# A change to a kernel

A Trainium2 kernel in raw Bass. Each change is traced through the code before it is run; then its result is given, and at the end why.

## The inputs

From the reference program:

~~~python
kernel_name = 'mk_sandwich_d1_jaxref_r8_0d0db9'
~~~

The reference program's inputs, by name, type and shape:

~~~text
L0_attn_x: float32 [4, 1024, 128]
L0_attn_segment_pos: int32 [8, 512]
L0_attn_a_param: float32 [128]
L0_attn_ig_w: float32 [8, 16, 16]
L0_attn_ig_b: float32 [8, 16]
L0_attn_ag_w: float32 [8, 16, 16]
L0_attn_ag_b: float32 [8, 16]
L0_ffn_gate_w: float32 [8, 128]
L0_ffn_expert_bias: float32 [8]
L0_ffn_w_up: float32 [8, 176, 128]
L0_ffn_w_down: float32 [8, 128, 176]
L0_ffn_shared_w_up: float32 [176, 128]
L0_ffn_shared_w_down: float32 [128, 176]
~~~

## The kernel

This version passes the check below. Parts that the changes do not touch are left out, as marked.

~~~python
from contextlib import ExitStack
import concourse.bass as bass
from concourse import mybir
ALU = mybir.AluOpType
ACT = mybir.ActivationFunctionType
AX = mybir.AxisListType
F32 = mybir.dt.float32
BF16 = mybir.dt.bfloat16
I32 = mybir.dt.int32
P = 128
LN_EPS = 1e-5
MULT_FLOOR = 1e-7
# ... lines 13 to 16 left out
NEWTON_STEPS = 3
NEWTON_OPS = 3 * NEWTON_STEPS + 3
def sandwich_kernel(nc, x, a_param, ig_w, ig_b, ag_w, ag_b, gate_w, expert_bias,
                    w_up, w_down, shared_up, shared_down, out):
    B, T, D = x.shape
    H, BW, _ = ig_w.shape
    E, HID, _ = w_up.shape
    TOK = B * T
    NT = TOK // P
    GT = 4
    GW = GT * P
    NG = TOK // GW
    GPB = NG // B
    HT = E * HID // P
    SH = HID // 2
    NUP = HT + 2
    assert D == P and E * HID % P == 0 and NG == B * GPB and T == GPB * GW
    DOWN = []
    for j in range(HT):
        for e in range(E):
            lo, hi = max(0, e * HID - j * P), min(P, (e + 1) * HID - j * P)
            if lo < hi:
                DOWN.append((j, e, lo, hi))
    NBLK = len(DOWN)
    CHUNKS = [(0, 3), (3, 6), (6, 9), (9, HT)]
    POOL_SQ = (1, 3, 5, 7, HT, HT + 1)
    NPOOL = len(POOL_SQ)
    NPOOL_E = sum(k < HT for k in POOL_SQ)
    NROUTER = 17
    NLN = 5
# ... lines 47 to 53 stand in the diff
        def sb(name, shape, dt=F32):
            return ctx.enter_context(nc.sbuf_tensor(name, shape, dt))
        def ps(name, shape, dt=F32):
            return ctx.enter_context(nc.psum_tensor(name, shape, dt))
        def sem(name):
            return ctx.enter_context(nc.semaphore(name))
        psT = ps("psT", [P, GT, P])
        psF = ps("psF", [P, 512])
        psU = ps("psU", [P, 2, 512])
        psZ = ps("psZ", [P, 2, E, P])
        logits = psF[:, P:2 * P].rearrange("p (t e) -> p t e", t=GT)[:, :, 0:E]
# ... lines 65 to 68 left out
        gate_nat = sb("gate_nat", [E, P])
        gateT = sb("gateT", [P, E])
        ebias = sb("ebias", [P, E])
        rank = sb("rank", [P, E])
# ... lines 73 to 75 left out
        wup_nat = sb("wup_nat", [P, HT, P])
        wdn_nat = sb("wdn_nat", [P, E * HID])
        sup_nat = sb("sup_nat", [SH, 2, P])
        sdn_nat = sb("sdn_nat", [P, HID])
        wupT = sb("wupT", [P, HT, P], BF16)
# ... lines 81 to 83 left out
        x_tok = sb("x_tok", [P, NT, P])
        xn_tok = sb("xn_tok", [P, 2, GT, P])
        xn3_tok = sb("xn3_tok", [P, 2, GT, P])
# ... lines 87 to 93 left out
        x3T = sb("x3T", [P, 2, GW])
        x3b = sb("x3b", [P, 2, GW], BF16)
        gb = sb("gb", [P, 2, HT, GW], BF16)
        hs = sb("hs", [SH, 2, 2, GW])
        zs = sb("zs", [P, 2, E, P], BF16)
# ... lines 99 to 103 left out
        rstd = sb("rstd", [P, 4, NT])
# ... lines 105 to 109 left out
        er = sb("er", [P, 2, GT, E])
        rt = sb("rt", [P, 12, GT, E])
        rm = sb("rm", [P, 4, GT])
        w2 = sb("w2", [P, NT, E])
# ... lines 114 to 119 left out
        s_wrt = sem("s_wrt")
# ... lines 121 to 124 left out
        s_id = sem("s_id")
        s_idb = sem("s_idb")
        s_const = sem("s_const")
        s_rank = sem("s_rank")
        s_sp = sem("s_sp")
        s_spd = sem("s_spd")
# ... lines 131 to 137 stand in the diff
        s_ln = sem("s_ln")
        s_st = [sem(f"s_st{k}") for k in range(4)]
        s_r = [sem(f"s_r{k}") for k in range(4)]
        s_nm = [sem(f"s_nm{k}") for k in range(4)]
        s_xn0 = sem("s_xn0")
        s_xn = sem("s_xn")
        s_xn3 = sem("s_xn3")
# ... lines 145 to 159 left out
        s_hp = sem("s_hp")
        s_x2 = sem("s_x2")
        s_x3p = sem("s_x3p")
        s_x3 = sem("s_x3")
        s_x3b = sem("s_x3b")
        s_rt = sem("s_rlog")
        s_er = sem("s_er")
        s_w = sem("s_w")
        s_up = sem("s_up")
        s_relu = sem("s_relu")
        s_sqd = sem("s_sqd")
        s_sqp = sem("s_sqp")
# ... lines 172 to 174 left out
        s_fe = sem("s_fe")
        s_y = sem("s_y")
        s_kk = sem("s_kk")
        s_wgb = sem("s_wgb")
        s_o2 = sem("s_o2")
        s_out = [sem(f"s_out{k}") for k in range(2)]
        block = ctx.enter_context(nc.Block())
        def tiles(g):
# ... lines 183 to 193 stand in the diff
                sp.dma_start(x_tok[:, tiles(g), :], x_dram[:, tiles(g), :]).then_inc(s_x[g], 16)
            sp.dma_start(wup_nat[:, :, :], w_up.rearrange("e h d -> (e h) d").rearrange("(j p) d -> p j d", p=P)
                         ).then_inc(s_wup, 16)
            sp.dma_start(wdn_nat[:, :].rearrange("d (e h) -> d e h", e=E), w_down.rearrange("e d h -> d e h")
                         ).then_inc(s_wdn, 16)
            sp.dma_start(sup_nat[:, :, :], shared_up.rearrange("(c p) d -> p c d", p=SH)).then_inc(s_wsh, 16)
            sp.dma_start(sdn_nat[:, :], shared_down).then_inc(s_wsh, 16)
            sp.dma_start(gate_nat[:, :], gate_w).then_inc(s_wrt, 16)
            sp.dma_start(ebias[:, :], expert_bias.rearrange("(o e) -> o e", o=1).broadcast_to([P, E])
                         ).then_inc(s_wrt, 16)
# ... lines 204 to 209 left out
        def _(pool):
# ... lines 211 to 221 left out
            for e in range(E):
                nc.gpsimd.memset(rank[:, e:e + 1], float(E - e)).then_inc(s_rank, 1)
            def normalise(k, g, dst, done):
                pool.wait_ge(s_nm[k], g + 1)
                for i in range(GT):
                    t = g * GT + i
                    last = nc.gpsimd.tensor_scalar(dst[:, g % 2, i, :], x_tok[:, t, :], rstd[:, k, t:t + 1],
                                                   nmr[:, k, t:t + 1], ALU.mult, ALU.add)
                last.then_inc(done, 1)
            def gate_input(g):
                pool.wait_ge(s_u, g + 1)
                pool.wait_ge(s_m, g + 1)
                nc.gpsimd.tensor_tensor(gx[:, g, :], gx[:, g, :], mu[:, g, :], ALU.mult).then_inc(s_n, 1)
            def log_ratio(b):
                pool.wait_ge(s_L, b + 1)
                nc.gpsimd.tensor_tensor(qs[:, b, 1:T], Ls[:, 1:T], Ls[:, 0:T - 1], ALU.subtract).then_inc(s_lq, 1)
            for g in range(1, NG):
                if g == NLN:
                    for gg in range(GPB):
                        gate_input(gg)
                if g >= 2:
                    pool.wait_ge(s_xp, g - 1)
                normalise(0, g, xn_tok, s_xn)
            def zero_rows():
                pool.wait_ge(s_we, len(PREP))
                for n, (j, e, lo, hi) in enumerate(DOWN):
                    if lo > 0:
                        nc.gpsimd.affine_select(out=wdT[:, n, :], in_=wdT[:, n, :], compare_op=ALU.is_ge, fill=0.0,
                                                base=-lo, pattern=[[0, P]], channel_multiplier=1).then_inc(s_wm, 1)
# ... lines 251 to 269 stand in the diff
                            pool.wait_ge(s_relu, NUP * e + k + 1)
                            v = gb[:, e % 2, k, :] if k < HT else hs[:, e % 2, k - HT, :]
                            nc.gpsimd.tensor_tensor(v, v, v, ALU.mult).then_inc(s_sqp, 1)
                    if i == 3 and d >= 0:
                        pool.wait_ge(s_y, d + 1)
                        if d >= 2:
                            pool.wait_ge(s_out[d % 2], 16 * (d // 2))
                        nc.gpsimd.tensor_tensor(ob[:, d % 2, :, :], fs[:, d % 2, :, :], x_tok[:, tiles(d), :],
                                                ALU.add).then_inc(s_o2, 1)
        @block.scalar
        def _(act):
            nc.scalar.preload_act_table_set("natural_log_exp_and_others")
# ... lines 282 to 287 left out
            def inv_std(k, g):
# ... lines 289 to 292 left out
                nc.scalar.activation(rstd[:, k, tiles(g)], lnv[:, k, tiles(g)], ACT.Exp,
                                     scale=-0.5).then_inc(s_r[k], 1)
            def evacuate(n):
                kind, lo, hi = PREP[n]
                act.wait_ge(s_wt, n + 1)
                src = psW
                if kind == "up":
                    nc.scalar.copy(wupT[:, lo:hi, :], src[:, 0:hi - lo, :]).then_inc(s_we, 1)
                elif kind == "down":
                    for m, (j, e, _, _) in enumerate(DOWN):
                        if lo <= j < hi:
                            last = nc.scalar.copy(wdT[:, m, :], src[:, j - lo, :])
                    last.then_inc(s_we, 1)
                else:
                    nc.scalar.copy(supT[:, :, :], src[:, 0:2, 0:SH])
                    nc.scalar.copy(sdnT[:, :, :], src[0:SH, 2:4, :])
                    nc.scalar.copy(gateT[:, :], src[:, 0, SH:SH + E]).then_inc(s_we, 1)
# ... lines 310 to 328 left out
            def gates(g):
                if 2 <= g + 1 < NG:
                    copy_xT(g + 1)
                act.wait_ge(s_z, g + 1)
                zx = psZ[:, g % 2, 0:4, :].rearrange("p e d -> p (e d)")
                za = psZ[:, g % 2, 4:8, :].rearrange("p e d -> p (e d)")
                nc.scalar.activation(laf[:, g, :], za, ACT.Tanh, bias=agb, scale=0.5).then_inc(s_ta, 1)
                nc.scalar.activation(gx[:, g, :], zx, ACT.Tanh, bias=igb, scale=0.5).then_inc(s_t, 1)
                act.wait_ge(s_ta, g + 1)
                nc.scalar.activation(mu[:, g, :], laf[:, g, :], ACT.Exp, bias=sp8, scale=sp8).then_inc(s_a2, 1)
            def multiplier(g):
                act.wait_ge(s_ym, g + 1)
                nc.scalar.activation(mu[:, g, :], mu[:, g, :], ACT.Ln, scale=-0.25).then_inc(s_lnm, 1)
                act.wait_ge(s_lnm, g + 1 - GPB)
                nc.scalar.activation(mu[:, g, :], mu[:, g, :], ACT.Exp, scale=0.5).then_inc(s_m, 1)
            def ratio(b):
                act.wait_ge(s_lq, b + 1)
                nc.scalar.activation(qs[:, b, 1:T], qs[:, b, 1:T], ACT.Exp).then_inc(s_q, 1)
            def relu(g, k):
                n = NUP * g + k
                act.wait_ge(s_up, n + 1)
                if g >= 2 and k == 0:
                    act.wait_ge(s_down, GT * (g - 1))
                if g >= 2 and k == HT:
                    act.wait_ge(s_f, GT * (g - 1))
                if k < HT:
                    nc.scalar.activation(gb[:, g % 2, k, :], psU[:, n % 2, :], ACT.Relu).then_inc(s_relu, 1)
                else:
                    nc.scalar.activation(hs[:, g % 2, k - HT, :], psU[0:SH, n % 2, :], ACT.Relu).then_inc(s_relu, 1)
            def copy_x3(c):
                act.wait_ge(s_x3p, c + 1)
                if c >= 2:
                    act.wait_ge(s_up, NUP * (c - 1))
                flat = psT[:, :, :].rearrange("p t d -> p (t d)")
                nc.scalar.copy(x3T[:, c % 2, :], flat).then_inc(s_x3, 1)
                nc.scalar.copy(x3b[:, c % 2, :], flat).then_inc(s_x3b, 1)
            for g in range(GPB):
                gates(g)
                evacuate(g)
            nc.scalar.preload_act_table_set("sqrt_and_others")
            for g in range(GPB):
                act.wait_ge(s_ym, g + 1)
# ... lines 371 to 403 stand in the diff
                        u = t - 1
                        act.wait_ge(s_f, u + 1)
                        if u >= 2 * GT and u % GT == 0:
# ... lines 407 to 419 stand in the diff
                        for ii in range(GT):
                            u = d * GT + ii
                            v = fs[:, d % 2, ii, :]
                            last = nc.scalar.activation(v, v, ACT.Identity, bias=kk[:, u:u + 1],
                                                        scale=rstd[:, 3, u:u + 1])
                        last.then_inc(s_y, 1)
        @block.tensor
        def _(pe):
            def prepare(n):
                kind, lo, hi = PREP[n]
                if n >= 1:
                    pe.wait_ge(s_we, n)
                dst = psW
                if kind == "up":
                    pe.wait_ge(s_wup, 16)
                    for j in range(lo, hi):
                        last = nc.tensor.transpose(dst[:, j - lo, :], wup_nat[:, j, :], ident[:, :])
                elif kind == "down":
                    pe.wait_ge(s_wdn, 16)
                    for j in range(lo, hi):
                        last = nc.tensor.transpose(dst[:, j - lo, :], wdn_nat[:, j * P:(j + 1) * P], ident[:, :])
                else:
                    pe.wait_ge(s_wsh, 32)
                    pe.wait_ge(s_wrt, 32)
                    for c in range(2):
                        nc.tensor.transpose(dst[:, c, 0:SH], sup_nat[:, c, :], ident[0:SH, 0:SH])
                        nc.tensor.transpose(dst[0:SH, 2 + c, :], sdn_nat[:, c * SH:(c + 1) * SH], ident[:, :])
                    last = nc.tensor.transpose(dst[:, 0, SH:SH + E], gate_nat[:, :], ident[0:E, 0:E])
                last.then_inc(s_wt, 1)
            def gates(g):
                pe.wait_ge(s_xT, g + 1)
                if g >= 2:
                    pe.wait_ge(s_t, g - 1)
                nc.tensor.matmul(psZ[:, g % 2, 0:4, :].rearrange("p e d -> p (e d)"), wgx[:, :], xT[:, g, :],
                                 start=True, stop=True)
                nc.tensor.matmul(psZ[:, g % 2, 4:8, :].rearrange("p e d -> p (e d)"), wga[:, :], xT[:, g, :],
                                 start=True, stop=True).then_inc(s_z, 1)
            def transpose_x(g):
                pe.wait_ge(s_xn if g else s_xn0, max(g, 1))
                if g >= 2:
                    pe.wait_ge(s_xT, g - 1)
                for i in range(GT):
                    last = nc.tensor.transpose(psU[:, g % 2, i * P:(i + 1) * P], xn_tok[:, g % 2, i, :], ident[:, :])
                last.then_inc(s_xp, 1)
# ... lines 464 to 471 left out
            def up(g, k):
                n = NUP * g + k
                if n == 0:
                    pe.wait_ge(s_we, PREP.index(("up", 8, HT)) + 1)
                if k == 0:
                    pe.wait_ge(s_x3b, g + 1)
                if n >= 2:
                    pe.wait_ge(s_relu, n - 1)
                else:
                    pe.wait_ge(s_xT, NG)
                if k < HT:
                    nc.tensor.matmul(psU[:, n % 2, :], wupT[:, k, :], x3b[:, g % 2, :],
                                     start=True, stop=True).then_inc(s_up, 1)
                else:
                    nc.tensor.matmul(psU[0:SH, n % 2, :], supT[:, k - HT, :], x3T[:, g % 2, :],
                                     start=True, stop=True).then_inc(s_up, 1)
            def down(t):
                g, i = divmod(t, GT)
                if i == 0:
                    pe.wait_ge(s_sqd, (HT - NPOOL_E) * (g + 1))
                    pe.wait_ge(s_sqp, NPOOL * g + NPOOL_E)
# ... lines 493 to 496 left out
                if t == 0:
                    pe.wait_ge(s_wm, n_masked)
                    pe.wait_ge(s_we, len(PREP))
                m = 0
                started = set()
                while m < NBLK:
# ... lines 503 to 505 left out
                    last = nc.tensor.matmul(psZ[:, t % 2, e:e + c, :].rearrange("p e d -> p (e d)"),
                                            gb[:, g % 2, j, i * P:(i + 1) * P],
                                            wdT[:, m:m + c, :].rearrange("p e d -> p (e d)"),
                                            start=e // 4 not in started, stop=m + c == NBLK, skip_group_check=True)
                    started.add(e // 4)
                    m += c
                last.then_inc(s_down, 1)
            def total(t):
                g, i = divmod(t, GT)
                if i == 0:
                    pe.wait_ge(s_sqp, NPOOL * (g + 1))
                if i == GT - 1:
                    pe.wait_ge(s_er, min(g + 3, NG))
                pe.wait_ge(s_zs, t + 1)
                if t >= 1:
                    pe.wait_ge(s_fe, t)
                for e in range(E):
                    nc.tensor.matmul(psF[:, 0:P], identb[:, :], zs[:, t % 2, e, :], start=e == 0, stop=False)
                for c in range(2):
                    last = nc.tensor.matmul(psF[:, 0:P], hs[:, g % 2, c, i * P:(i + 1) * P], sdnT[:, c, :],
                                            start=False, stop=c == 1)
# ... lines 527 to 564 stand in the diff
                        up(e, k)
                    if 0 <= t < NT:
                        down(t)
# ... lines 568 to 574 stand in the diff
                    if i > 0:
# ... lines 576 to 598 stand in the diff
                last.then_inc(s_dv, 1)
                stc[0] += 1
            def aggregate(k, g):
                dve.wait_ge(s_dv, stc[0])
                for i in range(GT):
                    last = nc.vector.bn_aggr(mv[:, k, g * GT + i, :], st[:, g * GT + i, :])
                last.then_inc(s_st[k], 1)
            def statistics(k, g, src):
                bn(k, g, src)
                aggregate(k, g)
            def neg_mean(k, g):
                dve.wait_ge(s_r[k], g + 1)
                return nc.vector.scalar_tensor_tensor(out=nmr[:, k, tiles(g)], in0=mv[:, k, tiles(g), 0], scalar=-1.0,
                                                      in1=rstd[:, k, tiles(g)], op0=ALU.mult, op1=ALU.mult
                                                      ).then_inc(s_nm[k], 1)
            def normalise(k, g, dst):
                for i in range(GT):
                    t = g * GT + i
                    last = nc.vector.tensor_scalar(dst[:, g % 2, i, :], x_tok[:, t, :], rstd[:, k, t:t + 1],
                                                   nmr[:, k, t:t + 1], ALU.mult, ALU.add)
                return last
# ... lines 620 to 626 left out
            def rsqrt_step(k, lo, hi, n):
                w = slice(lo * GT, hi * GT)
                v, y, r = vn[:, k, w], yn[:, k, w], rn[:, k, w]
                ts, stt = nc.vector.tensor_scalar, nc.vector.scalar_tensor_tensor
                scale = (-0.5) ** NEWTON_STEPS
                m, part = divmod(n - 2, 3)
                if n == 0:
# ... lines 634 to 640 stand in the diff
                    if part == 0:
                        ins = stt(out=r, in0=y, scalar=0.25 ** m, in1=y, op0=ALU.mult, op1=ALU.mult)
                    if part == 1:
                        ins = nc.vector.tensor_tensor(r, r, v, ALU.mult)
                    if part == 2:
                        ins = stt(out=y, in0=r, scalar=3.0, in1=y, op0=ALU.subtract, op1=ALU.mult)
                if n == 2 + 3 * NEWTON_STEPS:
                    ts(rstd[:, k, w], y, scale, None, ALU.mult).then_inc(s_r[k], hi - lo)
# ... lines 649 to 661 stand in the diff
                for n, w in enumerate((wgx, wga)):
                    nc.vector.tensor_tensor(w[:, :].rearrange("p (h j) -> p h j", h=H),
                                            gw_nat[:, n, :].unsqueeze(1).broadcast_to([P, H, BW]),
                                            head[:, :].unsqueeze(2).broadcast_to([P, H, BW]), ALU.mult
                                            ).then_inc(s_wgb, 1)
                nc.vector.tensor_scalar(igb, igb, 0.5, None, ALU.mult).then_inc(s_spd, 1)
                nc.vector.tensor_scalar(agb, agb, 0.5, None, ALU.mult).then_inc(s_spd, 1)
                dve.wait_ge(s_sp, 3)
                nc.vector.scalar_tensor_tensor(out=spt[:, 4:5], in0=apar, scalar=0.0, in1=spt[:, 3:4],
                                               op0=ALU.max, op1=ALU.add).then_inc(s_spd, 1)
                dve.wait_ge(s_spd, 3)
                nc.vector.tensor_scalar(sp4, spt[:, 4:5], -RGLRU_C / 2, None, ALU.mult).then_inc(s_spd, 1)
                nc.vector.tensor_scalar(sp8, spt[:, 4:5], -RGLRU_C, None, ALU.mult).then_inc(s_spd, 1)
            for g in range(NG):
                dve.wait_ge(s_x[g], 16)
                statistics(0, g, lambda i: x_tok[:, g * GT + i, :])
                if 1 <= g <= NLN:
                    neg_mean(0, g - 1)
                if g == 1:
                    dve.wait_ge(s_nm[0], 1)
                    normalise(0, 0, xn_tok).then_inc(s_xn0, 1)
                if g == 2:
                    gate_constants()
            def prefix(b):
                dve.wait_ge(s_la, GPB * (b + 1))
                if b >= 1:
                    dve.wait_ge(s_lq, b)
                nc.vector.tensor_tensor_scan(Ls[:, 1:T], la[:, b, 0:T - 1], zeroc.broadcast_to([P, T - 1]),
                                             -LN_PREFIX_FLOOR, ALU.add, ALU.max).then_inc(s_L, 1)
            dve.wait_ge(s_spd, 5)
            def log_ratio(b):
                dve.wait_ge(s_L, b + 1)
                nc.vector.tensor_tensor(qs[:, b, 1:T], Ls[:, 1:T], Ls[:, 0:T - 1], ALU.subtract).then_inc(s_lq, 1)
            def gate_product(g, n):
                if n == 0:
                    dve.wait_ge(s_t, g + 1)
                    nc.vector.scalar_tensor_tensor(out=gx[:, g, :], in0=gx[:, g, :], scalar=1.0, in1=xT[:, g, :],
                                                   op0=ALU.add, op1=ALU.mult).then_inc(s_u, 1)
                if n == 1:
                    dve.wait_ge(s_a2, g + 1)
                    nc.vector.tensor_scalar(mu[:, g, :], mu[:, g, :], 1.0, -MULT_FLOOR, ALU.subtract,
                                            ALU.min).then_inc(s_ym, 1)
                if n == 2:
                    nc.vector.tensor_scalar(laf[:, g, :], laf[:, g, :], sp4, sp4, ALU.mult, ALU.add).then_inc(s_la, 1)
            def scan(c):
                b, half = divmod(c, GPB)
                dve.wait_ge(s_q, b + 1)
                dve.wait_ge(s_n, c + 1)
                if half:
                    dve.wait_ge(s_h, c)
                if c >= 2:
                    dve.wait_ge(s_hp, c - 1)
                nc.vector.tensor_tensor_scan(hT[:, c % 2, :], qs[:, b, half * GW:(half + 1) * GW], gx[:, c, :],
                                             hT[:, (c - 1) % 2, GW - 1:GW] if half else 0.0,
                                             ALU.mult, ALU.add).then_inc(s_h, 1)
            def square(e, k):
                dve.wait_ge(s_relu, NUP * e + k + 1)
                v = gb[:, e % 2, k, :]
                nc.vector.tensor_tensor(v, v, v, ALU.mult).then_inc(s_sqd, 1)
            def router(g, n):
                def R(n):
                    return rt[:, n, :, :]
                def over_e(v):
                    return v.unsqueeze(2).broadcast_to([P, GT, E])
                def over_t(v):
                    return v.unsqueeze(1).broadcast_to([P, GT, E])
                tt = nc.vector.tensor_tensor
                if n == 0:
                    dve.wait_ge(s_er, g + 1)
                    ins = nc.vector.tensor_scalar(R(0), er[:, g % 2, :, :], 1.0, None, ALU.add)
                else:
                    dve.wait_ge(s_rv, (NROUTER - 1) * g + n)
                if n == 1:
                    ins = nc.vector.reciprocal(R(1), R(0))
                if n == 2:
                    ins = tt(R(2), R(1), over_t(ebias[:, :]), ALU.add)
                pick, m = divmod(n - 3, 6)
                src, key, hot = 2 + 4 * pick, 3 + 4 * pick, 5 + 4 * pick
                if 3 <= n <= 13:
                    if m == 0:
                        ins = nc.vector.tensor_reduce(rm[:, 2 * pick, :], R(src), AX.X, ALU.max)
                    if m == 1:
                        ins = tt(R(key), R(src), over_e(rm[:, 2 * pick, :]), ALU.is_equal)
                    if m == 2:
                        ins = tt(R(key + 1), R(key), over_t(rank[:, :]), ALU.mult)
                    if m == 3:
                        ins = nc.vector.tensor_reduce(rm[:, 2 * pick + 1, :], R(key + 1), AX.X, ALU.max)
                    if m == 4:
                        ins = tt(R(hot), R(key + 1), over_e(rm[:, 2 * pick + 1, :]), ALU.is_equal)
                    if m == 5:
                        ins = nc.vector.scalar_tensor_tensor(out=R(6), in0=R(5), scalar=-3e38, in1=R(2),
                                                             op0=ALU.mult, op1=ALU.add)
                if n == 14:
                    ins = tt(R(10), R(5), R(9), ALU.add)
                if n == 15:
                    ins = tt(R(11), R(10), R(1), ALU.mult)
                if n == 16:
                    ins = tt(w2[:, tiles(g), :], R(11), R(11), ALU.mult)
# ... lines 760 to 770 stand in the diff
                rsqrt_step(0, NLN, NG, n)
# ... lines 772 to 782 stand in the diff
                            break
                    if i == 3 and c + 1 < NG:
                        scan(c + 1)
                    if i == 0 and c < NG:
                        dve.wait_ge(s_hp, c + 1)
# ... lines 788 to 808 stand in the diff
                        if i == 0:
                            dve.wait_ge(s_w, g + 1)
                        if t >= 2:
                            dve.wait_ge(s_f, t - 1)
                        nc.vector.tensor_tensor(zs[:, t % 2, :, :], psZ[:, t % 2, :, :],
                                                w2[:, t, :].unsqueeze(2).broadcast_to([P, E, P]),
                                                ALU.mult).then_inc(s_zs, 1)
                    if i == 3:
                        for e, k in ups_of(g, i):
                            if k not in POOL_SQ:
                                square(e, k)
                    if i == 1 and c < NG:
                        dve.wait_ge(s_x2, c + 1)
# ... lines 822 to 835 stand in the diff
                        ins = nc.vector.bn_stats(st[:, u, :], fs[:, (u // GT) % 2, u % GT, :])
                        if u % GT == GT - 1:
                            ins.then_inc(s_dv, 1)
                            stc[0] += 1
                            route()
                            aggregate(3, d)
                    if i == 2 and d >= 0:
                        neg_mean(3, d)
                        route()
                        dve.wait_ge(s_nm[3], d + 1)
                        nc.vector.tensor_tensor(kk[:, tiles(d)], nmr[:, 1, tiles(d)], nmr[:, 3, tiles(d)],
                                                ALU.add).then_inc(s_kk, 1)
                    route()
                    for e, k in ups_of(g, i):
                        if i < 3 and k not in POOL_SQ:
                            square(e, k)
                            route()
                    for n in steps:
                        router(g + 1, n)
# ... lines 855 to 873 left out
~~~

## The check

Each version is built for the chip and then run in the instruction-level simulator with its race detector on. The run must end, and the outputs must be finite and agree with the reference within bounds. A version can fail by a data race, a semaphore race, a deadlock, NaN or inf, wrong values, a read of memory that it has not written, or a refusal by the build. The simulator fills memory that was never written with NaN and refuses most reads of bytes that still belong to an earlier tile.

## Change 1, to the kernel above

~~~diff
--- before.py
+++ after.py
@@ -47,7 +47,7 @@
     ROUTE = [(0, 5), (5, 8), (8, 11), (11, NROUTER)]
     def ups_of(g, i):
         shared = [(g, HT), (g, HT + 1)] if i == 0 and 0 <= g < NG else []
-        return shared + [(g + 1, k) for k in range(*CHUNKS[i]) if 0 <= g + 1 < NG]
+        return shared + [(g + 1, k) for k in range(*CHUNKS[i]) if g + 1 < NG]
     x_dram = x.rearrange("b (c p) d -> p (b c) d", p=P)
     out_dram = out.rearrange("b (c p) d -> p (b c) d", p=P)
     with ExitStack() as ctx:
@@ -131,7 +131,7 @@
         s_wt = sem("s_wt")
         s_we = sem("s_we")
         s_wm = sem("s_wm")
-        s_nw = sem("s_nw")
+        s_nw = [sem(f"s_nw{k}") for k in range(3)]
         s_lnm = sem("s_lnm")
         s_dv = sem("s_dv")
         s_rv = sem("s_rv")
@@ -183,11 +183,8 @@
             return slice(g * GT, (g + 1) * GT)
         PREP = [("small", 0, 5), ("up", 0, 4), ("up", 4, 8), ("up", 8, HT), ("down", 0, 4), ("down", 4, 8),
                 ("down", 8, HT)]
+        FIRST_UPS = {NG - 2: range(0, 4), NG - 1: range(4, HT)}
         psW = psF[:, :].rearrange("p (t d) -> p t d", d=P)
-        def slot_group(g, i):
-            q = GPB + GT * (g + 2) + i
-            return q if g < 0 and q < NG else None
-        NB = GPB
         @block.sync
         def _(sp):
             for g in range(NG):
@@ -251,19 +248,27 @@
                     if hi < P:
                         nc.gpsimd.affine_select(out=wdT[:, n, :], in_=wdT[:, n, :], compare_op=ALU.is_ge, fill=0.0,
                                                 base=hi - 1, pattern=[[0, P]], channel_multiplier=-1).then_inc(s_wm, 1)
-            for g in range(-2, NG + 1):
+            def squares(g, lo, hi):
+                for k in POOL_SQ:
+                    if lo <= k < hi:
+                        pool.wait_ge(s_relu, NUP * g + k + 1)
+                        v = gb[:, g % 2, k, :] if k < HT else hs[:, g % 2, k - HT, :]
+                        nc.gpsimd.tensor_tensor(v, v, v, ALU.mult).then_inc(s_sqp, 1)
+            log_ratio(1)
+            squares(0, 0, 4)
+            zero_rows()
+            log_ratio(2)
+            squares(0, 4, HT)
+            gate_input(GPB)
+            log_ratio(3)
+            for g in range(NG + 1):
                 for i in range(GT):
                     c, d = g + 2, g - 1
                     if i == 2 and c < NG:
                         if c >= 2:
                             pool.wait_ge(s_x3p, c - 1)
                         normalise(2, c, xn3_tok, s_xn3)
-                    if g < 0 and i % GPB == 1 and (g, i) != (-2, 1):
-                        log_ratio((GPB + GT * (g + 2) + i - 2) // GPB)
-                    if (g, i) == (-1, 2):
-                        gate_input(GPB)
-                        zero_rows()
-                    if i == 1 and -1 < g and g + 3 < NG:
+                    if i == 1 and g + 3 < NG:
                         gate_input(g + 3)
                     for e, k in ups_of(g, i):
                         if k in POOL_SQ:
@@ -371,33 +376,40 @@
                 nc.scalar.activation(mu[:, g, :], mu[:, g, :], ACT.Sqrt, scale=-0.25).then_inc(s_m, 1)
             nc.scalar.preload_act_table_set("exp_and_others")
             ratio(0)
-            for g in range(-2, NG + 1):
+            def exp_logits(c):
+                act.wait_ge(s_rt, c + 1)
+                if c >= 2:
+                    act.wait_ge(s_w, c - 1)
+                nc.scalar.activation(er[:, c % 2, :, :], logits, ACT.Exp, scale=-1.0).then_inc(s_er, 1)
+            for q in range(GPB, NG):
+                gates(q)
+                if 0 <= q - GPB - 2 < 2:
+                    copy_x3(q - GPB - 2)
+                if q < len(PREP):
+                    evacuate(q)
+                for k in FIRST_UPS.get(q, ()):
+                    relu(0, k)
+            exp_logits(0)
+            exp_logits(1)
+            nc.scalar.preload_act_table_set("natural_log_exp_and_others")
+            multiplier(GPB)
+            ratio(1)
+            for g in range(NG + 1):
                 for i in range(GT):
                     t = GT * g + i
                     c, d = g + 2, g - 1
-                    q = slot_group(g, i)
-                    if q is not None:
-                        gates(q)
-                    if i == 3 and g < 0:
-                        copy_x3(c)
-                    if q is not None and q < len(PREP):
-                        evacuate(q)
-                    if (g, i) == (-1, 2):
-                        nc.scalar.preload_act_table_set("natural_log_exp_and_others")
-                        ratio(1)
-                        multiplier(GPB)
-                    if i == 2 and NB <= c < NG:
+                    if i == 2 and c < NG:
                         inv_std(2, c)
                     if i == 2 and d >= 0:
                         inv_std(3, d)
                     ups = ups_of(g, i)
                     for e, k in ups[:2]:
                         relu(e, k)
-                    if i == 0 and NB <= c < NG:
+                    if i == 0 and c < NG:
                         inv_std(1, c)
                     for e, k in ups[2:]:
                         relu(e, k)
-                    if i == 3 and 0 <= g and c < NG:
+                    if i == 3 and c < NG:
                         copy_x3(c)
                         act.wait_ge(s_rt, c + 1)
                     if 1 <= t <= NT:
@@ -407,13 +419,8 @@
                             act.wait_ge(s_o2, u // GT - 1)
                         nc.scalar.copy(fs[:, (u // GT) % 2, u % GT, :], psF[:, 0:P]).then_inc(s_fe, 1)
                     if i == 3 and c < NG:
-                        act.wait_ge(s_rt, c + 1)
-                        if c >= 2:
-                            act.wait_ge(s_w, c - 1)
-                        nc.scalar.activation(er[:, c % 2, :, :], logits, ACT.Exp, scale=-1.0).then_inc(s_er, 1)
-                    if i == 0 and 0 <= g and g + 3 < NG:
-                        multiplier(g + 3)
-                    if i == 2 and g > 0 and c % 2 == 1 and (c + 1) // 2 < B:
+                        exp_logits(c)
+                    if i == 2 and c % 2 == 1 and (c + 1) // 2 < B:
                         ratio((c + 1) // 2)
                     if i == 3 and d >= 0:
                         act.wait_ge(s_kk, d + 1)
@@ -527,38 +534,54 @@
                 last.then_inc(s_f, 1)
             def transpose_x3(c):
                 pe.wait_ge(s_xn3, c + 1)
-                pe.wait_ge(s_x2, c + 1)
+                pe.wait_ge(s_x2, max(c + 1, 2))
+                if c == 1:
+                    pe.wait_ge(s_x3b, 1)
                 for ii in range(GT):
                     last = nc.tensor.transpose(psT[:, ii, :], xn3_tok[:, c % 2, ii, :], ident[:, :])
                 last.then_inc(s_x3p, 1)
             def transpose_h(c):
                 pe.wait_ge(s_h, c + 1)
-                if c >= 1:
+                if c == 1:
+                    pe.wait_ge(s_x2, 1)
+                if c >= 2:
                     pe.wait_ge(s_x3b, c)
                 for ii in range(GT):
                     last = nc.tensor.transpose(psT[:, ii, :], hT[:, c % 2, ii * P:(ii + 1) * P], ident[:, :])
                 last.then_inc(s_hp, 1)
+            def router_logits(c):
+                pe.wait_ge(s_x3, c + 1)
+                if c >= 1:
+                    pe.wait_ge(s_er, c)
+                if c >= 3:
+                    pe.wait_ge(s_fe, GT * (c - 2) + 2)
+                for ii in range(GT):
+                    last = nc.tensor.matmul(logits[:, ii, :], x3T[:, c % 2, ii * P:(ii + 1) * P],
+                                            gateT[:, :], start=True, stop=True)
+                last.then_inc(s_rt, 1)
             n_masked = sum((lo > 0) + (hi < P) for _, _, lo, hi in DOWN)
+            transpose_h(0)
+            for q in range(GPB, NG):
+                gates(q)
+                if q + 2 < NG:
+                    transpose_x(q + 2)
+                if 0 <= q - GPB - 2 < 2:
+                    transpose_x3(q - GPB - 2)
+                if q < len(PREP):
+                    prepare(q)
+                if q == GPB + 1:
+                    transpose_h(1)
+                for k in FIRST_UPS.get(q, ()):
+                    up(0, k)
+            pe.wait_ge(s_we, len(PREP))
+            router_logits(0)
+            router_logits(1)
             pe.wait_ge(s_idb, 1)
-            for g in range(-2, NG + 1):
+            transpose_h(2)
+            for g in range(NG + 1):
                 for i in range(GT):
                     t = GT * g + i
                     c = g + 2
-                    q = slot_group(g, i)
-                    if q is not None:
-                        gates(q)
-                        if q + 2 < NG:
-                            transpose_x(q + 2)
-                    if g < 0 and i == 3:
-                        transpose_x3(c)
-                    if q is not None and q < len(PREP):
-                        if q >= GPB + GT:
-                            pe.wait_ge(s_er, 1)
-                        prepare(q)
-                    if (g, i) == (-2, 0):
-                        transpose_h(0)
-                    if (g, i) == (-2, 3):
-                        transpose_h(1)
                     ups = ups_of(g, i)
                     early = 2 if i else 0
                     for e, k in ups[:early]:
@@ -568,7 +591,7 @@
                     if i == 0:
                         for e, k in ups:
                             up(e, k)
-                    if i == 3 and 0 <= g and c < NG:
+                    if i == 3 and c < NG:
                         transpose_x3(c)
                     if 1 <= t <= NT:
                         total(t - 1)
@@ -576,23 +599,13 @@
                         for e, k in ups[early:]:
                             up(e, k)
                     if i == 3 and c < NG:
-                        pe.wait_ge(s_x3, c + 1)
-                        if g < 0:
-                            pe.wait_ge(s_we, min(len(PREP), slot_group(-2, 3) + 1 if c == 0 else NG))
-                        if c >= 1:
-                            pe.wait_ge(s_er, c)
-                        if t >= 2:
-                            pe.wait_ge(s_fe, t - 1)
-                        for ii in range(GT):
-                            last = nc.tensor.matmul(logits[:, ii, :], x3T[:, c % 2, ii * P:(ii + 1) * P],
-                                                    gateT[:, :], start=True, stop=True)
-                        last.then_inc(s_rt, 1)
-                    if i == 3 and GPB <= c + 1 < NG:
+                        router_logits(c)
+                    if i == 3 and c + 1 < NG:
                         transpose_h(c + 1)
         @block.vector
         def _(dve):
             stc = [0]
-            newton = [0]
+            newton = [0, 0, 0]
             def bn(k, g, src):
                 for i in range(GT):
                     last = nc.vector.bn_stats(st[:, g * GT + i, :], src(i))
@@ -634,7 +647,7 @@
                     dve.wait_ge(s_st[k], hi)
                     ins = ts(v, mv[:, k, w, 1], 1.0, LN_EPS, ALU.mult, ALU.add)
                 else:
-                    dve.wait_ge(s_nw, newton[0])
+                    dve.wait_ge(s_nw[k], newton[k])
                 if n == 1:
                     ins = ts(y.bitcast(I32), v.bitcast(I32), -0.5, RSQRT_BITS, ALU.mult, ALU.add)
                 if 2 <= n < 2 + 3 * NEWTON_STEPS:
@@ -649,13 +662,8 @@
                     stt(out=nmr[:, k, w], in0=mv[:, k, w, 0], scalar=-scale, in1=y, op0=ALU.mult, op1=ALU.mult
                         ).then_inc(s_nm[k], hi - lo)
                 else:
-                    ins.then_inc(s_nw, 1)
-                    newton[0] += 1
-            def rsqrt(k, lo, hi, q=None):
-                for n in range(NEWTON_OPS):
-                    rsqrt_step(k, lo, hi, n)
-                    if q is not None and n % 3 == 2 and n < 9:
-                        gate_product(q, n // 3)
+                    ins.then_inc(s_nw[k], 1)
+                    newton[k] += 1
             def gate_constants():
                 dve.wait_ge(s_gates, 16 * 5)
                 dve.wait_ge(s_wg0, 3)
@@ -760,11 +768,24 @@
                     ins.then_inc(s_w, 1)
                 else:
                     ins.then_inc(s_rv, 1)
-            dve.wait_ge(s_rank, E)
-            dve.wait_ge(s_wrt, 32)
-            for g in range(GPB):
+            def add_residual(c):
+                for ii in range(GT):
+                    u = c * GT + ii
+                    last = nc.vector.scalar_tensor_tensor(out=x_tok[:, u, :], in0=psT[:, ii, :],
+                                                          scalar=rstd[:, 1, u:u + 1], in1=x_tok[:, u, :],
+                                                          op0=ALU.mult, op1=ALU.add)
+                last.then_inc(s_x2, 1)
+            def h_statistics(c):
+                dve.wait_ge(s_hp, c + 1)
+                statistics(1, c, lambda ii: psT[:, ii, :])
+            def x2_statistics(c):
+                dve.wait_ge(s_x2, c + 1)
+                statistics(2, c, lambda ii: x_tok[:, c * GT + ii, :])
+            def gate_products(g):
                 for n in range(3):
                     gate_product(g, n)
+            gate_products(0)
+            gate_products(1)
             prefix(0)
             log_ratio(0)
             for n in range(NEWTON_OPS // 2):
@@ -772,11 +793,54 @@
             scan(0)
             for n in range(NEWTON_OPS // 2, NEWTON_OPS):
                 rsqrt_step(0, NLN, NG, n)
-            for g in range(-2, NG + 1):
+            scan(1)
+            h_statistics(0)
+            for n in range(NEWTON_OPS):
+                rsqrt_step(1, 0, 1, n)
+            dve.wait_ge(s_r[1], 1)
+            add_residual(0)
+            x2_statistics(0)
+            h_statistics(1)
+            for n in range(NEWTON_OPS):
+                rsqrt_step(2, 0, 1, n)
+                rsqrt_step(1, 1, 2, n)
+            dve.wait_ge(s_nm[2], 1)
+            normalise(2, 0, xn3_tok).then_inc(s_xn3, 1)
+            dve.wait_ge(s_r[1], 2)
+            add_residual(1)
+            gate_product(2, 0)
+            x2_statistics(1)
+            for n in range(NEWTON_OPS):
+                rsqrt_step(2, 1, 2, n)
+                if n in (2, 4):
+                    gate_product(2, n // 2)
+                if n in (6, 8, 10):
+                    gate_product(3, n // 2 - 3)
+            dve.wait_ge(s_nm[2], 2)
+            normalise(2, 1, xn3_tok).then_inc(s_xn3, 1)
+            prefix(1)
+            gate_products(4)
+            gate_products(5)
+            for k in range(0, 4):
+                if k not in POOL_SQ:
+                    square(0, k)
+            prefix(2)
+            gate_products(6)
+            for k in range(4, HT):
+                if k not in POOL_SQ:
+                    square(0, k)
+            gate_products(7)
+            dve.wait_ge(s_rank, E)
+            dve.wait_ge(s_wrt, 32)
+            scan(2)
+            for n in range(NROUTER):
+                router(0, n)
+            prefix(3)
+            for g in range(NG + 1):
                 for i in range(GT):
                     t = GT * g + i
                     c, d = g + 2, g - 1
-                    steps = iter(range(*ROUTE[i]) if 0 <= g + 1 < NG else ())
+                    steps = iter(range(*ROUTE[i]) if g + 1 < NG else ())
                     def route():
                         for n in steps:
                             router(g + 1, n)
@@ -788,21 +852,11 @@
                         bn(1, c, lambda ii: psT[:, ii, :])
                         route()
                         aggregate(1, c)
-                        if c < NB:
-                            rsqrt(1, c, c + 1, None if g == -2 else slot_group(g, i) - 1)
-                    if i == 2 and NB <= c < NG:
+                    if i == 2 and c < NG:
                         neg_mean(2, c)
                     if i == 1 and c < NG:
-                        if c < NB:
-                            dve.wait_ge(s_r[1], c + 1)
-                        else:
-                            neg_mean(1, c)
-                        for ii in range(GT):
-                            u = c * GT + ii
-                            last = nc.vector.scalar_tensor_tensor(out=x_tok[:, u, :], in0=psT[:, ii, :],
-                                                                  scalar=rstd[:, 1, u:u + 1], in1=x_tok[:, u, :],
-                                                                  op0=ALU.mult, op1=ALU.add)
-                        last.then_inc(s_x2, 1)
+                        neg_mean(1, c)
+                        add_residual(c)
                         route()
                     if 0 <= t < NT:
                         dve.wait_ge(s_down, t + 1)
@@ -822,14 +876,7 @@
                         bn(2, c, lambda ii: x_tok[:, c * GT + ii, :])
                         route()
                         aggregate(2, c)
-                        if c < NB:
-                            rsqrt(2, c, c + 1, slot_group(g, i) - 1)
                     route()
-                    if g < 0 and i >= 2 and GPB <= GPB + GT * (g + 2) + i - 1 < NG:
-                        for n in range(3):
-                            gate_product(GPB + GT * (g + 2) + i - 1, n)
-                    if g < 0 and i % GPB == 0 and (g, i) != (-2, 0):
-                        prefix((GPB + GT * (g + 2) + i - 1) // GPB)
                     if 2 <= t <= NT + 1:
                         u = t - 2
                         dve.wait_ge(s_fe, u + 1)
~~~

### Trace

1. The hunks in order.
- ups_of: drops the lower bound `0 <= g + 1`.
- s_nw: one semaphore becomes three, one per k.
- FIRST_UPS is added; slot_group and NB are removed.
- Pool: the negative-g trips become a straight prologue (log_ratio, squares, zero_rows, gate_input). normalise(2, c) for c = 0, 1 leaves Pool.
- ACT: prologue over q with gates, copy_x3, evacuate, relu(0, k), two exp_logits, `multiplier(GPB)` and `ratio(1)`. The main loop starts at 0 and its tail is edited.
- PE: the waits on psT (one bank) change, router_logits is factored out, and a prologue is added.
- DVE: newton becomes a list, helpers are added, and the prologue writes xn3_tok and uses s_xn3, s_x2, s_r[1] and s_nm[2].

2. Constants. psZ `[P, 2, E, P]` is indexed 0:4 and 4:8, so E = 8. The DVE prologue runs gate_products up to 7 and calls prefix(3), which fits NG = 8, B = 4, GPB = 2. PREP has 7 entries. CHUNKS ends at (9, HT); HT = 11 is taken, with NUP = 13. FIRST_UPS is {6: 0..3, 7: 4..HT-1}.

3. ups_of. Every caller now has g >= 0. For g = 0, i = 0 it gives (0,HT), (0,HT+1), (1,0), (1,1), (1,2). The prologue issues n = 0..HT-1, so the sequence n continues without a gap. At g = 7 only the shared pair remains, and at g = 8 nothing. This closes.

4. s_nw. Do the interleaved `rsqrt_step(2, 0, 1, n)` and `rsqrt_step(1, 1, 2, n)` confuse their counts? Each waits `s_nw[k] >= newton[k]` and increments only its own entry, and v, y, r are indexed by k. k = 3 goes through inv_std. Three entries suffice.

5. psT, shared by h and x3. transpose_h(0) leads to DVE statistics and add_residual(0), so s_x2 = 1. transpose_h(1) waits `s_x2, 1`. add_residual(1) makes s_x2 = 2, and transpose_x3(0) waits `max(c + 1, 2)` = 2. copy_x3(0) gives s_x3b = 1, awaited by transpose_x3(1). transpose_h(2) waits s_x3b >= 2. Every reader of the bank finishes before the next writer.

6. xn3_tok. DVE writes slots 0 and 1 and raises s_xn3 to 2. Pool's first write is c = 2, behind `s_x3p >= 1` and `s_nm[2] >= 3`. The latter comes from neg_mean(2, 2), which DVE issues after both of its normalises. Two engines increment s_xn3, but in a forced order.

7. psF. router_logits loses the old c = 2 wait (t = 3, s_fe >= 2). Does it matter? total(2) comes just before it on PE and itself waits `s_fe, t` = 2. ACT's copy of fs(2) still stands behind `act.wait_ge(s_rt, c + 1)`, so PE's logits writes do not meet that read. For total(0) against exp_logits(1): up(1, 0), n = 13, waits s_relu >= 12, and relu(0, 11) follows exp_logits(1) on ACT, which is strict FIFO. Prepare's use of the bank closes at `pe.wait_ge(s_we, len(PREP))`.

8. Does the prologue block itself? PE's first item, transpose_h(0), needs scan(0). That needs s_n >= 1 from Pool's gate_input(0), which stands before Pool's wait for s_xp 4 at g = 5. transpose_h(1) follows transpose_x(5), which needs s_xn >= 5. Pool's normalise(0, 5) needs s_nm[0] >= 6, and DVE finishes that Newton run before scan(1). up(0, 0) needs s_xT = 8 from the copy at the head of ACT gates(6), ahead of its wait for s_z. No cycle here. The initial PE and xT-copy lines are left out, but the changes do not touch them.

9. End of the prologue. ACT: exp_logits(0) and exp_logits(1) against PE router_logits(0) and (1), with s_rt 1, s_er 1, s_rt 2, s_er 2. Then multiplier(2) waits s_ym >= 3, which DVE gave inside the second Newton run, and raises s_m. ratio(1) waits s_lq >= 2 from Pool's log_ratio(1). Pool's gate_input(2) waits s_u >= 3 and s_m >= 3, then raises s_n to 3. DVE scan(2) waits s_q 2 and s_n 3. prefix(3) needs s_la 8 and s_lq 3, and Pool's log_ratio(2) has already gone. Pool's log_ratio(3) follows. The prologue completes.

10. The s_m budget in the main loop. Pool still has, for g = 0..4:
`if i == 1 and g + 3 < NG: gate_input(g + 3)`, whose waits are s_u >= g + 4 and `pool.wait_ge(s_m, g + 1)` with argument g + 3, so s_m >= 4 at g = 0 and s_m >= 8 at g = 4. Who supplies them? The old ACT tail had
`if i == 0 and 0 <= g and g + 3 < NG: multiplier(g + 3)`, giving groups 3..7. The new tail removes both lines and replaces them with nothing: after the fs copy comes exp_logits(c), then the ratio condition, then the s_kk block. The hunk header counts 13 lines to 8, which matches three context lines, two added lines and three more context lines, so no unseen line holds the call.

11. Does another line increment s_m? The Sqrt loop over range(GPB) adds 2, and `multiplier(GPB)` in the prologue adds 1. The other ACT edits contain no multiplier call, and the DVE and Pool blocks increment s_m nowhere in the printed lines. The left-out ACT lines are unchanged, and the old budget 2 + 1 + 5 = 8 already matches NG exactly. The new total is 3.

12. Consequence at g = 0. Pool does its i = 0 squares, then stops at i = 1 in gate_input(3): s_u >= 4 holds, s_m >= 4 never does. s_n stays 3. DVE at i = 3 calls scan(3), which waits `s_n, c + 1` = 4 and stops. transpose_h(3) on PE then lacks s_h = 4. Pool never issues normalise(2, 2) either, so PE stops at transpose_x3(2), waiting s_xn3 >= 3. ACT's copy_x3(2) waits s_x3p >= 3. Every engine with work left is blocked.

13. Remaining places. ratio((c + 1)//2) at i == 2 without `g > 0`: c = g + 2 is odd first at g = 1, so the dropped term changes nothing. x3T reuse: copy_x3(2) waits s_up >= 13, and router_logits(0) stands earlier on PE, whose matmuls complete in program order. s_rank and s_wrt are awaited before router(0, 0), ahead of the first use of rank and ebias. No race found.

14. Weighing. One fault stands, and it is certain on every schedule: five multiplier calls vanished from ACT while Pool's five waits for them remain. Nothing traced before it produces a race or a bad value. The forecast is a hang in the first main-loop trip, at Pool's wait for s_m >= 4.

Verdict before the run: it deadlocks (chance of passing: 2 in 100).

### Result

The version deadlocked.

~~~text
DeadlockException: Deadlock detected!
simulate(): machine quiescent with 8 timeline(s) still parked — deadlock:
  Core 0: PL is stuck at I-191 (TensorTensor, kernel.py:231): s_m (Sem155) is 3 and must be >= 4. Everything found on this core that adds to it has run; ACT I-512 (Activation, kernel.py:348) is the last in program order.
  Core 0: DVE is stuck at I-2764 (EventSemaphore, just before kernel.py:722): s_n (Sem156) is 3 and must be >= 4. PL I-191 (TensorTensor, kernel.py:231) would add 1, but PL is stuck at it; 4 more instructions would add to it.
  Core 0: PE is stuck at I-1251 (EventSemaphore, just before kernel.py:541): s_xn3 (Sem145) is 2 and must be >= 3. PL I-201 (TensorScalarPtr, kernel.py:225) would add 1, but comes 7 instructions after I-191, where PL is stuck; 5 more instructions would add to it.
  Core 0: SP is stuck at I-67 (DMACopy, kernel.py:203): s_o2 (Sem180) is 0 and must be >= 1. PL I-226 (TensorTensor, kernel.py:282) would add 1, but comes 22 instructions after I-191, where PL is stuck; 7 more instructions would add to it.
  Core 0: ACT is stuck at I-554 (EventSemaphore, just before kernel.py:368): s_x3p (Sem163) is 2 and must be >= 3. PE I-1255 (Matmult, kernel.py:541) would add 1, but comes 4 instructions after I-1251, where PE is stuck; 5 more instructions would add to it.
~~~

## Trying a fix

Steps 10 to 12 found this fault: `s_m` stands at 3 where PL's I-191, in `gate_input(3)`, needs 4. Five of the message's eight parked timelines are printed. A repair must restore five `multiplier` calls on ACT; their old place keeps each before the matching Pool wait.

~~~diff
--- before.py
+++ after.py
@@ -421,4 +421,6 @@
                     if i == 3 and c < NG:
                         exp_logits(c)
+                    if i == 0 and g + 3 < NG:
+                        multiplier(g + 3)
                     if i == 2 and c % 2 == 1 and (c + 1) // 2 < B:
                         ratio((c + 1) // 2)
~~~

Groups 3 to 7 each get one increment, so `s_m` ends at 2 + 1 + 5 = 8, Pool's last demand. `multiplier(3)` needs `s_ym` at 4, supplied in the DVE prologue, and `s_lnm` at 2, supplied by its own `Ln`. No wait points back to Pool's `gate_input` of that trip. The remaining risk is a race or wrong value in later trips that the hang hid; the printed waits on `psF`, `psT` and `xn3_tok` make that unlikely. Chance of passing: 85 in 100.

The patched version passed the check.

The run confirms that with the five `multiplier` calls back the main loop ends, the outputs agree with the reference, and no race appears; the patched version was not run on a chip. The patch cures the fault and gives up no part of the change: the prologues stay, and `0 <= g` is not needed because the loop starts at 0. The hunks passed together, so none is proven alone.

## Why change 1 failed

A wait for a count above the sum of all increments never ends; the rule comes from the code and the message. Before the change, `if i == 0 and 0 <= g and g + 3 < NG:` protected these lines by giving each of Pool's later `gate_input` calls its own `multiplier`. The Trainium skill's page on debugging hangs lists unsatisfiable semaphore waits as a cause of hangs, so a chip would hang too (not run).

The trace in hindsight. The trace's forecast was right. Step 10 decided it by setting Pool's five kept calls against the removed ACT pair, and step 11 counted the total that the message prints. The stops in the message also settle that the prologue completes, the doubt of steps 8 and 9. Step 2 inferred E, NG and HT rather than reading them all, and step 8 leaned on left-out PE and xT-copy lines. Step 4's "Each waits" is too wide: `n == 0` waits on `s_st[k]` instead, and the last step raises `s_r[k]` and `s_nm[k]`, not `s_nw[k]`; its conclusion stands. Step 9's "second Newton run" is the loop with `rsqrt_step(2, 1, 2, n)`, the second run for `k = 2` and not the second in the DVE prologue. The race checks of steps 5, 6, 7 and 13 are supported by the patched version's pass, in the simulator only.

To carry over. When part of a loop is moved into a prologue, list each conditional call of the old body and count its semaphore's increments against every wait kept on that semaphore, over the main-loop trips as well as the prologue.
